# A change to a kernel

A Trainium2 kernel in raw Bass. Each change is traced through the code before it is run; then its result is given, and at the end why.

## The inputs

From the reference program:

~~~python
kernel_name = 'mk_prb_d2_jaxref_r8_58c9eb'
~~~

The reference program's inputs, by name, type and shape:

~~~text
L0_attn_hidden_states: float32 [2, 1024, 128]
L0_attn_q_w: float32 [768, 128]
L0_attn_k_w: float32 [768, 128]
L0_attn_v_w: float32 [192, 128]
L0_attn_a_w: float32 [6, 128]
L0_attn_b_w: float32 [6, 128]
L0_attn_g_w: float32 [192, 128]
L0_attn_o_w: float32 [128, 192]
L0_attn_conv_q_w: float32 [768, 4]
L0_attn_conv_k_w: float32 [768, 4]
L0_attn_conv_v_w: float32 [192, 4]
L0_attn_A_log: float32 [6]
L0_attn_dt_bias: float32 [6]
L0_attn_norm_weight: float32 [192]
L0_ffn_Wqkv: float32 [6, 128, 3072]
L0_ffn_q_scale: float32 [6, 64]
L0_ffn_k_scale: float32 [6, 64]
L0_ffn_Wo: float32 [6, 1024, 128]
L0_ffn_ln_g: float32 [6, 128]
L0_ffn_ln_b: float32 [6, 128]
L0_ffn_W1: float32 [6, 128, 682]
L0_ffn_b1: float32 [6, 682]
L0_ffn_W2: float32 [6, 341, 128]
L0_ffn_b2: float32 [6, 128]
L1_attn_Wq: float32 [128, 128]
L1_attn_bq: float32 [128]
L1_attn_Wk: float32 [128, 128]
L1_attn_bk: float32 [128]
L1_attn_Wv: float32 [128, 128]
L1_attn_bv: float32 [128]
L1_attn_Wo: float32 [128, 128]
L1_attn_bo: float32 [128]
L1_ffn_col_emb: float32 [16, 128]
L1_ffn_gate_w1: float32 [128, 64]
L1_ffn_gate_b1: float32 [64]
L1_ffn_gate_w2: float32 [64, 16]
L1_ffn_gate_b2: float32 [16]
L1_ffn_W_cols: float32 [16, 128, 32]
L1_ffn_b_cols: float32 [16, 32]
L1_ffn_proj_w: float32 [512, 128]
L1_ffn_proj_b: float32 [128]
L1_ffn_ln_g: float32 [128]
L1_ffn_ln_b: float32 [128]
~~~

## The kernel

This version passes the check below. Parts that the changes do not touch are left out, as marked.

~~~python
from contextlib import ExitStack
import numpy as np
import concourse.bass as bass
from concourse import mybir
F32 = mybir.dt.float32
BF16 = mybir.dt.bfloat16
I32 = mybir.dt.int32
ALU = mybir.AluOpType
ACT = mybir.ActivationFunctionType
AX = mybir.AxisListType.X
P = 128
BATCH, SEQ, D = 2, 1024, 128
# ... lines 13 to 18 left out
    def sb(name, shape, dt=F32):
        return ctx.enter_context(nc.sbuf_tensor(name, shape, dt))
# ... lines 21 to 32 left out
def rsqrt(eng, y, x, tmp, low, shift, done, n, tick):
    def step(ins, k):
        ins.then_inc(done, 1)
        eng.wait_ge(done, n + k)
        eng.sem_inc(tick, 1)
# ... lines 38 to 44 left out
        last = eng.tensor_tensor(y, tmp, y, ALU.mult)
# ... lines 46 to 48 left out
def normalise(nc, x, xn, xnT, ident, tag):
    GT = 4
    with ExitStack() as ctx:
        sb, ps, sem = buffers(nc, ctx)
# ... lines 53 to 61 left out
        def _(dve):
# ... lines 63 to 68 left out
            for g in range(NT // GT):
                s = slice(GT * g, GT * g + GT)
                dve.tensor_tensor(xn[:, s, :], x[:, s, :], mv[:, s, 0:1].to_broadcast([P, GT, D]), ALU.subtract).then_inc(centred, 1)
            dve.wait_ge(rs_rdy, RSQRT_STEPS)
            for g in range(NT // GT):
                s = slice(GT * g, GT * g + GT)
                dve.wait_ge(centred, g + 1)
                dve.tensor_tensor(xn[:, s, :], xn[:, s, :],
                                  rstd[:, s].rearrange("p (t o) -> p t o", o=1).to_broadcast([P, GT, D]), ALU.mult).then_inc(xn_rdy, 1)
# ... lines 78 to 96 left out
def gated_delta(nc, x, xn, ident, identb, dram):
    with ExitStack() as ctx:
        sb, ps, sem = buffers(nc, ctx)
# ... lines 100 to 106 left out
        cleared = sem("cleared")
        with ExitStack() as first:
            xnT = first.enter_context(nc.sbuf_tensor("xnT", [P, BATCH, KCONV - 1 + SEQ], F32))
            with nc.Block() as block:
                @block.vector
                def _(dve):
                    dve.memset(xnT[:, :, 0:KCONV - 1], 0.0)
                    dve.memset(vT[:], 0.0).then_inc(cleared, 1)
                    dve.wait_ge(cleared, 1)
            normalise(nc, x, xn, lambda t, n: xnT[:, t // TB, KCONV - 1 + P * (t % TB):KCONV - 1 + P * (t % TB + n)], ident, "n0")
            delta_inputs(nc, ident, xnT, kqT[:, 1], kqT[:, 0], vT, gate, (beta, logdecay), rinv, decay, dram)
        delta_chunks(nc, x[:].rearrange("p t d -> p (t d)"), ident, identb, kqT, vT, gate, beta, logdecay, rinv, decay, dram)
        delta_outputs(nc, x, ident, gate, dram)
GH, HK, HV, KCONV = 6, 128, 32, 4
KD, VD = GH * HK, GH * HV
# ... lines 122 to 127 stand in the diff
def delta_inputs(nc, ident, xnT, qT, kT, vT, gate, beta, rinv, decay, dram):
    beta, logdecay = beta
    with ExitStack() as ctx:
        sb, ps, sem = buffers(nc, ctx)
        w_qkv = sb("d_w_qkv", [P, 2 * KD + VD])
# ... lines 133 to 152 left out
        sums = norms[1]
        w_ld = sem("d_w_ld")
        init = sem("d_init")
# ... lines 156 to 176 left out
        def convolved(f, b):
            if f < GH:
                return qT[:, f, bass.ds(b * SEQ, SEQ)]
            if f < 2 * GH:
                return kT[:, f - GH, bass.ds(b * SEQ, SEQ)]
            return vT[0:rows(f), f - 2 * GH, bass.ds(b * SEQ, SEQ)]
        block = ctx.enter_context(nc.Block())
        @block.sync
        def _(sp):
            for dst, src in ((w_qkv[:], dram["d_w_qkv"]), (w_abg[:], dram["d_w_abg"]), (w_conv[:], dram["d_w_conv"]),
                             (dt_bias[:], dram["d_dt_bias"].broadcast_to([P, GH])),
                             (a_log[:], dram["d_a_log"].broadcast_to([P, GH])), (tri[:], dram["d_tri"])):
                sp.dma_start(dst, src).then_inc(w_ld, 16)
        @block.tensor
        def _(pe):
            pe.wait_ge(w_ld, 96)
            pe.wait_ge(init, 1)
            with pe.Fori(0, BATCH) as b:
                for f in range(NBLK):
# ... lines 196 to 198 left out
                    pe.sem_inc(tick["pe"], 1)
# ... lines 200 to 204 left out
                    if f >= 2:
# ... lines 206 to 209 left out
                        pe.sem_inc(tick["pe"], 1)
# ... lines 211 to 233 left out
        def _(act):
            act.wait_ge(init, 1)
            act.wait_ge(w_ld, 96)
            with act.Fori(0, BATCH) as b:
# ... lines 238 to 245 left out
                for f in range(NBLK):
# ... lines 247 to 251 left out
                    act.sem_inc(tick["act"], 1)
                    act.activation(convolved(f, b), conv[f % 2][0:m, :], ACT.Silu).then_inc(silu_rdy, 1)
                    if f < 2 * GH:
                        act.wait_ge(silu_rdy, i + 3)
                        act.wait_ge(norm_done, b * 2 * GH + f + 1)
                        act.sem_inc(tick["act"], 1)
                        act.activation(sqd[f % 2][:], convolved(f, b), ACT.Square).then_inc(sqd_rdy, 1)
                act.wait_ge(norm_done, b * 2 * GH + 2 * GH + 2)
                act.sem_inc(tick["act"], 1)
# ... lines 261 to 275 left out
            act.activation(decay[:].rearrange("p a t h -> p (a t h)"), sums[:, 0:3 * SMALL], ACT.Exp).then_inc(act_step, 1)
            act.wait_ge(act_step, 4)
        @block.vector
        def _(dve):
            dve.memset(unit[:], 0.0).then_inc(unit_rdy, 1)
            dve.wait_ge(unit_rdy, 1)
            dve.memset(unit[:, 2 * GH - 1:2 * GH], 1.0).then_inc(init, 1)
            dve.sem_inc(conv_rdy, 2)
            dve.sem_inc(silu_rdy, 2)
            dve.sem_inc(norm_done, 2)
            dve.sem_inc(norm_rdy, 1)
            dve.wait_ge(w_ld, 96)
            with dve.Fori(0, BATCH) as b:
                for f in range(NBLK):
# ... lines 290 to 293 left out
                    for j in range(KCONV - 1):
# ... lines 295 to 297 left out
                        dve.sem_inc(tick["dve"], 1)
# ... lines 299 to 304 left out
            def step(ins):
                nonlocal steps
                steps += 1
                ins.then_inc(gate_step, 1)
                dve.wait_ge(gate_step, steps)
            def over(row):
                return row[:].rearrange("p (o h) -> p o h", o=1).to_broadcast([P, NT, GH])
            dve.wait_ge(z_rdy, NT)
            step(dve.tensor_scalar(beta[:], zab[:, :, GH:2 * GH], -EXP_MAX, None, ALU.max))
            step(dve.tensor_tensor(za[:], zab[:, :, 0:GH], over(dt_bias), ALU.add))
# ... lines 315 to 326 left out
            step(dve.scalar_tensor_tensor(logdecay[:], pl[:], -1.0, over(a_log), ALU.mult, ALU.mult))
# ... lines 328 to 336 left out
            pool.wait_ge(rinv_step, RSQRT_STEPS)
            pool.tensor_scalar(rinv[:, 0:GH, :], rinv[:, 0:GH, :], float(HK) ** -0.5, None, ALU.mult).then_inc(rinv_rdy, 1)
            pool.wait_ge(rinv_rdy, 1)
def delta_chunks(nc, spare, ident, identb, kqT, vT, gate, beta, logdecay, rinv, decay, dram):
    with ExitStack() as ctx:
# ... lines 342 to 359 stand in the diff
        kn = carved(0, GH, P)
        bv = [carved(GH * P + VD * i, GH, HV) for i in range(2)]
        out = [carved(GH * P + VD * (2 + i), GH, HV) for i in range(2)]
        rhs = carved(GH * P + VD * 4, GH, HV)
        xs = carved(GH * P + VD * 5, GH, HV)
        xd = sb("c_xd", [P, GH, HV])
        u_ps = [ps(f"c_ups{a}", [P, 512]) for a in range(2)]
        w_ps = [ps(f"c_wps{a}", [P, 512]) for a in range(2)]
# ... lines 368 to 381 stand in the diff
        def has(m):
            return 0 <= m < UNITS
        def place(m):
            return m % BATCH, m % BATCH * TB + m // BATCH
        def tokens(m):
            b, t = place(m)
            return slice(P * t, P * t + P)
        def half(a):
            return slice(HALF * a, HALF * a + HALF)
        def heads(bank, n=P, k=HALF, at=0):
            return bank[:, at:at + k * n].rearrange("p (h t) -> p h t", h=k)
        def columns(x, l, odd):
            lead = " ".join("abc"[:len(x.shape) - 1])
            x = x.rearrange(f"{lead} (n e s) -> {lead} n e s", e=2, s=1 << l)
            return x[..., odd, :]
        def blocked(x, l):
# ... lines 398 to 431 stand in the diff
            def decays(m, a):
# ... lines 433 to 449 stand in the diff
                    h = 2 * p + k
# ... lines 451 to 492 stand in the diff
                    if l < LAST:
                        mm = pe.matmul(w[:, k, :], invT[m % 2][:, h, :], u[:, h, :], start=True, stop=True, skip_group_check=True)
                    else:
                        mm = pe.matmul(w[0:P // 2, k, :], u[P // 2:P, h, :], invT[m % 2][P // 2:P, h, P // 2:P], start=True, stop=True,
                                       skip_group_check=True)
                mm.then_inc(w_done, 1)
            def from_state(m, p):
                b = place(m)[0]
                if p == 0 and m >= 1:
                    pe.wait_ge(s_rdy, m)
                    pe.wait_ge(o_rdy, m)
                for h in (2 * p, 2 * p + 1):
                    for a in range(2):
                        mm = pe.matmul(s_ps[:, VD * a + HV * h:VD * a + HV * h + HV], kqT[:, a, h, tokens(m)], state[b][:, h, :],
                                       start=True, stop=True, skip_group_check=True)
                mm.then_inc(po_done, 1)
            def solve(m, a):
                pe.wait_ge(r_rdy, m + 1)
                pe.wait_ge(ttf_rdy, 2 * m + a + 1)
                for h in range(HALF * a, HALF * a + HALF):
                    mm = pe.matmul(s_ps[:, HV * h:HV * h + HV], invT[m % 2][:, h, :], rhs[:, h, :], start=True, stop=True,
                                   skip_group_check=True)
                mm.then_inc(x_done, 1)
            def to_state(m, p):
                pe.wait_ge(x_rdy, m + 1)
# ... lines 518 to 572 stand in the diff
                rows = slice(0, P) if l < LAST else slice(P // 2, P)
                act.wait_ge(u_done, at_level(m, l, a))
# ... lines 575 to 580 stand in the diff
                if m >= 1:
                    act.wait_ge(od_done, PAIRS * m)
                act.activation(kn[:, half(a), :], heads(g_ps), ACT.Copy).then_inc(kn_rdy, 1)
            def decay_factors(m, a):
                act.wait_ge(gam_done, 2 * m + a + 1)
# ... lines 586 to 606 stand in the diff
                t = place(m)[1]
                po = s_ps[:, 0:2 * VD].rearrange("p (a h v) -> p a h v", a=2, h=GH)
                dve.wait_ge(po_done, PAIRS * m + PAIRS)
                if m >= 2:
                    dve.wait_ge(out_rdy, m - 1)
                dve.tensor_tensor(out[m % 2], po[:, 1], per_head(decay[:, 0], m, HV), ALU.mult)
                if m >= 1:
                    dve.wait_ge(x_done, 2 * m)
                dve.wait_ge(bv_rdy, m + 1)
                for h in range(GH):
                    last = dve.scalar_tensor_tensor(rhs[:, h, :], po[:, 0, h, :], minus[:, t, h:h + 1], bv[m % 2][:, h, :], ALU.mult, ALU.add)
                last.then_inc(r_rdy, 1)
            def solution(m):
                x = heads(s_ps, HV, GH)
                dve.wait_ge(x_done, 2 * m + 2)
                if m >= 1:
                    dve.wait_ge(od_done, PAIRS * m)
                dve.tensor_copy(xs, x)
                dve.tensor_tensor(xd[:], x, per_head(fade, m, HV), ALU.mult).then_inc(x_rdy, 1)
            def advance(m):
                b = place(m)[0]
                dve.wait_ge(od_done, PAIRS * m + PAIRS)
                dve.wait_ge(s_dec, m + 1)
                dve.wait_ge(r_rdy, m + 1)
                dve.tensor_tensor(state[b][:], heads(s_ps, HV, GH, VD), state[b][:], ALU.add).then_inc(s_rdy, 1)
                dve.tensor_tensor(out[m % 2], heads(s_ps, HV, GH), out[m % 2], ALU.add).then_inc(o_rdy, 1)
            def take_values(m):
                dve.wait_ge(v_done, m + 1)
                if m >= 2:
                    dve.wait_ge(r_rdy, m - 1)
                dve.tensor_tensor(bv[m % 2], heads(g_ps, HV, GH), per_head(unnorm, m, HV), ALU.mult).then_inc(bv_rdy, 1)
# ... lines 638 to 653 stand in the diff
                if l < LAST:
                    part = columns(inv[m % 2][:, half(a), :], l, 0)
                    dve.tensor_tensor(part, part, blocked(w, l), ALU.subtract).then_inc(t_rdy, 1)
                else:
# ... lines 658 to 663 stand in the diff
            last.then_inc(init, 1)
            dve.tensor_scalar(minus[:], decay[:, 0], -1.0, None, ALU.mult)
            dve.reciprocal(unnorm[:], r_k).then_inc(small_rdy, 1)
            dve.wait_ge(small_rdy, 2)
            dve.tensor_tensor(gain[:], gain[:], r_k, ALU.mult).then_inc(small_rdy, 1)
# ... lines 669 to 698 stand in the diff
            def over(mask):
                return mask.rearrange("p (o t) -> p o t", o=1).to_broadcast([P, GH, P])
            def sums(m):
                if m >= 1:
                    pool.wait_ge(gam_done, 2 * m)
                pool.tensor_tensor(m1[:], over(tri[:, 0, :]), per_head(logdecay, m, P), ALU.mult).then_inc(m1_rdy, 1)
            def gains(m):
                pool.wait_ge(gt_rdy, 2 * m + 2)
# ... lines 707 to 725 stand in the diff
                if m >= 2:
                    pool.wait_ge(s_rdy, m - 1)
                pool.tensor_tensor(state[b][:], state[b][:], per_head(decay[:, 2], m, HV), ALU.mult).then_inc(s_dec, 1)
            def gated(m):
                t = place(m)[1]
# ... lines 731 to 763 stand in the diff
        nw = sb("o_nw", [P, VD])
        wo = sb("o_wo", [P, len(VB), D])
        sq = [sb(f"o_sq{i}", [P, VD]) for i in range(2)]
        ms = sb("o_ms", [P, NT])
# ... lines 768 to 773 left out
        x_ld, w_ld, ms_rdy, rs_rdy, on_rdy, tp_done, oT_rdy, y_done, x_rdy, tick = (sem("o_" + s) for s in (
            "x_ld", "w_ld", "ms_rdy", "rs_rdy", "on_rdy", "tp_done", "oT_rdy", "y_done", "x_rdy", "tick"))
        block = ctx.enter_context(nc.Block())
        @block.sync
        def _(sp):
            sp.dma_start(nw[:], dram["d_nw"].broadcast_to([P, VD])).then_inc(w_ld, 16)
            sp.dma_start(wo[:], dram["d_wo"]).then_inc(w_ld, 16)
# ... lines 781 to 797 left out
        def _(dve):
# ... lines 799 to 801 left out
            for t in range(NT):
# ... lines 803 to 805 left out
                if t >= 1:
                    dve.wait_ge(y_done, t)
                    dve.tensor_tensor(x[:, t - 1, :], x[:, t - 1, :], yp[(t - 1) % 2][:, 0:D], ALU.add).then_inc(x_rdy, 1)
            dve.wait_ge(y_done, NT)
            dve.tensor_tensor(x[:, NT - 1, :], x[:, NT - 1, :], yp[(NT - 1) % 2][:, 0:D], ALU.add).then_inc(x_rdy, 1)
            dve.wait_ge(x_rdy, NT)
        @block.tensor
        def _(pe):
            pe.wait_ge(w_ld, 32)
            for t in range(NT):
# ... lines 816 to 822 left out
                if t >= 2:
                    pe.wait_ge(x_rdy, t - 1)
# ... lines 825 to 827 left out
def delta_constants():
# ... lines 829 to 831 left out
    blocks = np.stack([(r // (2 * n) == t // (2 * n)) & (t % (2 * n) >= n) & (r % (2 * n) < n)
                       for n in (1 << l for l in range(LEVELS))], 1).astype(np.float32)
# ... lines 834 to 843 left out
DEPTH, HEADS, DH, WIN = 6, 16, 64, 32
# ... lines 845 to 869 left out
def local_layers(nc, x, h0, ident, identb, dram):
    with ExitStack() as ctx:
        sb, ps, sem = buffers(nc, ctx)
# ... lines 873 to 906 left out
        S = ps("l_S", [P, HEADS, 2 * WIN])
        T = [ps(f"l_T{i}", [P, 512]) for i in range(2)]
        O = [ps(f"l_O{i}", [P, 512]) for i in range(2)]
        const_ld = sem("l_const_ld")
        w_ld = [sem(f"l_w_ld{i}") for i in range(2)]
        tab_ld = [sem(f"l_tab_ld{i}") for i in range(2)]
        init = sem("l_init")
# ... lines 914 to 920 left out
        v_done, v_rdy, vw_rdy = (sem("l_" + s) for s in ("v_done", "v_rdy", "vw_rdy"))
        pT_done, pT_rdy, pv_done, oS_rdy, oT_done, oT_rdy, y_done, h_rdy = (sem("l_" + s) for s in (
            "pT_done", "pT_rdy", "pv_done", "oS_rdy", "oT_done", "oT_rdy", "y_done", "h_rdy"))
        x_done, x_rdy, st_rdy, mv_rdy, var_rdy, xn_rdy, xnT_done, xnT_rdy = (sem("l_" + s) for s in (
            "x_done", "x_rdy", "st_rdy", "mv_rdy", "var_rdy", "xn_rdy", "xnT_done", "xnT_rdy"))
        g_done, gl_rdy, a_done, u_rdy, f_done, f_rdy, edge_rdy, side_rdy = (sem("l_" + s) for s in (
# ... lines 927 to 940 left out
        def has(m):
            return 0 <= m < TILES
        @block.sync
        def _(sp):
            def weights(layer, part):
                c0, c1 = WPARTS[part]
                sp.dma_start(wts[layer % 2][:, c0:c1], dram["l_wts"][layer, :, c0:c1]).then_inc(w_ld[layer % 2], 16)
            def tables(layer):
                sp.dma_start(tab[layer % 2][:], dram["l_tables"]).then_inc(tab_ld[layer % 2], 16)
                sp.dma_start(scales[layer % 2][:].rearrange("p a d -> p (a d)"),
                             dram["l_scales"][layer:layer + 1].broadcast_to([P, 4 * DH])).then_inc(tab_ld[layer % 2], 16)
            def spread_values(m):
                p = m % 2
                sp.wait_ge(v_rdy, 2 * m + 2)
                if m >= 2:
                    sp.wait_ge(pv_done, m - 1)
                else:
                    sp.wait_ge(init, 2)
                for e in range(2):
                    r = DH * e
                    if m % TB:
                        sp.dma_start(vw[p][r:r + WIN, 0, :], vn[1 - p][P - WIN:P, e, :]).then_inc(vw_rdy, 16)
                    sp.dma_start(vw[p][r + WIN:r + DH, 0, :], vn[p][0:WIN, e, :]).then_inc(vw_rdy, 16)
                    sp.dma_start(vw[p][r:r + DH, 2, :], vn[p][WIN:WIN + DH, e, :]).then_inc(vw_rdy, 16)
                    if e == 0:
                        sp.dma_start(vw[p][r:r + DH, 3, :], vn[p][DH:P, e, :]).then_inc(vw_rdy, 16)
                    else:
                        sp.dma_start(vw[p][r:r + DH, 1, :], vn[p][0:DH, e, :]).then_inc(vw_rdy, 16)
# ... lines 969 to 971 left out
            sp.dma_start(maskb[:], dram["l_mask"]).then_inc(const_ld, 16)
# ... lines 973 to 977 left out
            for n in range(FIRST_SLOT, LAST_SLOT + 1):
                layer, t = n // NT + 1, n % NT
                if n >= NT and t == 0 and layer < DEPTH:
                    sp.wait_ge(rope_rdy, 4 * n)
                    tables(layer)
                if n >= NT and 6 <= t < 10 and layer < DEPTH:
                    sp.wait_ge(f_done, 4 * (layer - 1))
# ... lines 985 to 988 left out
        def _(pe):
# ... lines 990 to 1004 left out
            def project_v(m):
                for e in range(2):
# ... lines 1007 to 1010 left out
                    pe.matmul(O[e][:], cols(m), w_of(m)[:, C_V + 512 * e:C_V + 512 * e + 512],
                              start=True, stop=True).then_inc(v_done, 1)
# ... lines 1013 to 1327 left out
        def _(dve):
# ... lines 1329 to 1358 left out
            def sums(m):
                dve.wait_ge(e_rdy, m + 1)
                if m >= 1:
                    dve.wait_ge(p_rdy, m)
                dve.tensor_reduce(rs[:], sd[m % 2][:], AX, ALU.add).then_inc(rs_sum, 1)
                dve.wait_ge(rs_sum, m + 1)
                dve.reciprocal(rs[:], rs[:]).then_inc(rs_rdy, 1)
# ... lines 1366 to 1494 left out
                def step(ins, k):
                    ins.then_inc(rn_step, 1)
                    pool.wait_ge(rn_step, base + k)
# ... lines 1498 to 1515 left out
                def step(ins, j):
                    ins.then_inc(rn_step, 1)
                    pool.wait_ge(rn_step, base + j)
# ... lines 1519 to 1560 left out
def local_layer_constants():
    half = np.arange(0, DH, 2, dtype=np.float32)
# ... lines 1563 to 1592 left out
AH, AD = 16, D // 16
SPAN = 3 * P
QUADS, GROUP = 4, 4
VW, VS = 32, 16
RING = 3
def windowed_attention(nc, x, xnT, ident, dram):
    with ExitStack() as ctx:
        sb, ps, sem = buffers(nc, ctx)
# ... lines 1601 to 1613 left out
        inv = sb("a_inv", [P, AH])
        on = sb("a_on", [P, D])
        onT = sb("a_onT", [P, P])
        s_ps = [ps(f"a_s{i}", [P, 512]) for i in range(GROUP)]
        t_ps = [ps(f"a_t{i}", [P, 512]) for i in range(2)]
# ... lines 1619 to 1630 left out
        def has(t):
            return 0 <= t < NT
        def near(t):
            return -1 if t % TB else 0, 1 if t % TB < TB - 1 else 0
        def cols(t):
            lo, hi = near(t)
            return P * (1 + lo), P * (2 + hi)
        def around(t):
            lo, hi = near(t)
# ... lines 1640 to 1646 left out
        def _(pe):
# ... lines 1648 to 1672 left out
            def values(t, quads):
                lo, hi = near(t)
# ... lines 1675 to 1774 left out
        def _(dve):
# ... lines 1776 to 1790 left out
            def divide(t):
                heads = m_ps[:].rearrange("q (h e) -> q h e", h=AH)
# ... lines 1793 to 1833 left out
        def _(pool):
# ... lines 1835 to 1837 left out
            def clear(t, j):
                lo, hi = near(t)
                heads = slice(GROUP * j, GROUP * j + GROUP)
# ... lines 1841 to 1870 left out
def column_mixture(nc, x, xn, xnT, ident, dram):
    with ExitStack() as ctx:
        sb, ps, sem = buffers(nc, ctx)
# ... lines 1874 to 1916 left out
        def over(small, n):
            return small.rearrange("p (t o) -> p t o", o=1).to_broadcast([P, small.shape[1], n])
# ... lines 1919 to 1932 left out
        def _(pe):
# ... lines 1934 to 1937 left out
            def columns(g):
                for c in range(CB):
                    project(NG + g * CB + c, w[:, P * c:P * c + P], P, g)
# ... lines 1941 to 2140 left out
        sb, ps, sem = buffers(nc, ctx)
        x = sb("x", [P, NT, D])
        xn = sb("xn", [P, NT, D])
        ident = sb("ident", [P, P])
# ... lines 2145 to 2160 left out
def kernel(L0_attn_hidden_states, L0_attn_q_w, L0_attn_k_w, L0_attn_v_w, L0_attn_a_w, L0_attn_b_w, L0_attn_g_w, L0_attn_o_w,
# ... lines 2162 to 2174 left out
    tri, causal, blocks = delta_constants()
# ... lines 2176 to 2194 left out
    dram = {k: nc.dram_tensor("in_" + k, a.shape, mybir.dt.from_np(a.dtype), kind="ExternalInput").ap() for k, a in arrays.items()}
# ... lines 2196 to 2199 left out
~~~

## The check

Each version is built for the chip and then run in the instruction-level simulator with its race detector on. The run must end, and the outputs must be finite and agree with the reference within bounds. A version can fail by a data race, a semaphore race, a deadlock, NaN or inf, wrong values, a read of memory that it has not written, or a refusal by the build. The simulator fills memory that was never written with NaN and refuses most reads of bytes that still belong to an earlier tile.

## Change 1, to the kernel above

~~~diff
--- before.py
+++ after.py
@@ -122,6 +122,9 @@
 VB = [(0, 128), (128, VD - 128)]
 NBLK = 2 * GH + len(VB)
 LEVELS = 7
+FIRST, LAST = 4, LEVELS - 1
+BLK = 1 << FIRST
+PROBS = GH * P // BLK
 SMALL = NT * GH
 SERIES = range(15, 1, -2)
 GATE_G = 13 + len(SERIES)
@@ -342,18 +345,24 @@
         sb, ps, sem = buffers(nc, ctx)
         tri = sb("c_tri", [P, 3, P])
         causal = sb("c_causal", [P, P], BF16)
-        blocks = sb("c_blocks", [P, LEVELS, P], BF16)
+        blocks = sb("c_blocks", [P, LAST - FIRST, P], BF16)
         gain = sb("c_gain", [P, NT, GH])
         fade = sb("c_fade", [P, NT, GH])
         unnorm = sb("c_unnorm", [P, NT, GH])
         minus = sb("c_minus", [P, NT, GH])
         m1 = sb("c_m1", [P, GH, P])
         gt = sb("c_gt", [P, GH, P])
-        amt = [sb(f"c_amt{i}", [P, GH, 2, P]) for i in range(2)]
-        atm = [sb(f"c_atm{i}", [P, GH, P]) for i in range(3)]
+        amt = [sb(f"c_amt{i}", [P, GH, 2, P]) for i in range(3)]
+        atm = [sb(f"c_atm{i}", [P, GH, P]) for i in range(LAST - FIRST)]
         inv = [sb(f"c_inv{i}", [P, GH, P]) for i in range(2)]
         invT = [sb(f"c_invT{i}", [P, GH, P]) for i in range(2)]
         u = sb("c_u", [P, GH, P // 2])
+        eye = sb("c_eye", [PROBS, BLK, BLK])
+        bm = sb("c_bm", [PROBS, BLK, BLK])
+        bx = sb("c_bx", [PROBS, BLK, BLK])
+        bt = sb("c_bt", [PROBS, BLK, BLK])
+        lower_out = [nc.dram_tensor(f"c_lower_out{i}", (GH, P + 1, P), F32).ap() for i in range(2)]
+        first_in = [nc.dram_tensor(f"c_first_in{i}", (GH, P + 1, P), F32).ap() for i in range(2)]
         state = [sb(f"c_state{i}", [P, GH, HV]) for i in range(BATCH)]
         def carved(at, n, width):
             return spare[:, at:at + n * width].rearrange("p (h v) -> p h v", h=n)
@@ -368,14 +377,15 @@
         t_ps = [ps(f"c_tps{a}", [P, 512]) for a in range(2)]
         g_ps = ps("c_gps", [P, 512])
         s_ps = ps("c_sps", [P, 512])
-        (const_ld, small_rdy, scaled, init, m1_rdy, v_done, bv_rdy, gam_done, gt_rdy, gtc_rdy, kq_done, amt_rdy, atm_rdy, tt0_rdy,
-         t0_done, t0_rdy, u_done, u_rdy, w_done, t_rdy, ttf_rdy, tt_done, tt_rdy, kT_done, kn_rdy, po_done, r_rdy, x_done, x_rdy,
+        (const_ld, small_rdy, scaled, init, cleared, m1_rdy, v_done, bv_rdy, gam_done, gt_rdy, gtc_rdy, kq_done, amt_rdy, atm_rdy,
+         ao_done, bm_ld, bx_step, bx_rdy, xo_done, inv_ld,
+         u_done, u_rdy, w_done, t_rdy, ttf_rdy, tt_done, tt_rdy, kT_done, kn_rdy, po_done, r_rdy, x_done, x_rdy,
          od_done, s_dec, s_rdy, o_rdy, out_rdy) = (sem("c_" + s) for s in (
-            "const_ld small_rdy scaled init m1_rdy v_done bv_rdy gam_done gt_rdy gtc_rdy kq_done amt_rdy atm_rdy tt0_rdy "
-            "t0_done t0_rdy u_done u_rdy w_done t_rdy ttf_rdy tt_done tt_rdy kT_done kn_rdy po_done r_rdy x_done x_rdy "
+            "const_ld small_rdy scaled init cleared m1_rdy v_done bv_rdy gam_done gt_rdy gtc_rdy kq_done amt_rdy atm_rdy "
+            "ao_done bm_ld bx_step bx_rdy xo_done inv_ld "
+            "u_done u_rdy w_done t_rdy ttf_rdy tt_done tt_rdy kT_done kn_rdy po_done r_rdy x_done x_rdy "
             "od_done s_dec s_rdy o_rdy out_rdy").split())
         UNITS = BATCH * TB
-        LAST = LEVELS - 1
         HALF = GH // 2
         PAIRS = GH // 2
         block = ctx.enter_context(nc.Block())
@@ -398,34 +408,68 @@
             lead = " ".join("abc"[:len(x.shape) - 1])
             return x.rearrange(f"{lead} (n s) -> {lead} n s", s=1 << l)
         def at_level(m, l, a):
-            return 2 * LAST * m + 2 * (l - 1) + a + 1
+            return 2 * (LAST - FIRST + 1) * m + 2 * (l - FIRST) + a + 1
         def at_turn(m, l, a):
-            return 2 * (LAST - 1) * m + 2 * (l - 1) + a + 1
+            return 2 * (LAST - FIRST + 1) * m + 2 * (l - FIRST + 1) + a + 1
+        def at_change(m, l, a):
+            return 2 * (LAST - FIRST) * m + 2 * (l - FIRST) + a + 1
+        def rows_of(matrix):
+            return bass.AP(tensor=matrix.tensor, offset=0, ap=[[P, P], [(P + 1) * P, GH], [1, P]])
+        def diagonal_of(matrix):
+            return bass.AP(tensor=matrix.tensor, offset=0, ap=[[BLK * (P + 1), PROBS], [P, BLK], [1, BLK]])
         def per_head(small, m, n):
             t = place(m)[1]
             return small[:, t:t + 1, :].rearrange("p o h -> p h o").to_broadcast([P, GH, n])
-        def turned_level(s, l):
-            return (s, l - 1) if l >= 2 else None
         @block.sync
         def _(sp):
             sp.dma_start(tri[:], dram["d_tri"]).then_inc(const_ld, 16)
             sp.dma_start(causal[:], dram["d_causal"]).then_inc(const_ld, 16)
-            sp.dma_start(blocks[:], dram["d_blocks"]).then_inc(const_ld, 16)
+            sp.dma_start(blocks[:], dram["d_blocks"][:, FIRST:LAST, :]).then_inc(const_ld, 16)
+            sp.dma_start(eye[:], dram["ident"][0:BLK, 0:BLK].rearrange("(o i) c -> o i c", o=1).broadcast_to([PROBS, BLK, BLK]))\
+              .then_inc(const_ld, 16)
+            sp.wait_ge(cleared, 1)
+            for i in range(2):
+                sp.dma_start(rows_of(first_in[i]), inv[0][:]).then_inc(xo_done, 16)
+            sp.wait_ge(xo_done, 32)
+            for m in range(UNITS):
+                sp.wait_ge(amt_rdy, PAIRS * m + PAIRS)
+                if m >= 2:
+                    sp.wait_ge(bm_ld, 16 * (m - 1))
+                sp.dma_start(rows_of(lower_out[m % 2]), amt[m % 3][:, :, 0, :]).then_inc(ao_done, 16)
+                sp.wait_ge(ao_done, 16 * (m + 1))
+                if m >= 1:
+                    sp.wait_ge(bx_rdy, m)
+                sp.dma_start(bm[:], diagonal_of(lower_out[m % 2])).then_inc(bm_ld, 16)
+                sp.wait_ge(bx_rdy, m + 1)
+                if m >= 2:
+                    sp.wait_ge(inv_ld, 16 * (m - 1))
+                sp.dma_start(diagonal_of(first_in[m % 2]), bx[:]).then_inc(xo_done, 16)
+                sp.wait_ge(xo_done, 32 + 16 * (m + 1))
+                if m >= 2:
+                    sp.wait_ge(u_done, at_level(m - 2, LAST, 1))
+                    sp.wait_ge(tt_done, at_turn(m - 2, LAST - 1, 1))
+                sp.dma_start(inv[m % 2][:], rows_of(first_in[m % 2])).then_inc(inv_ld, 16)
         @block.tensor
         def _(pe):
             def turn_values(m):
-                if m >= 1:
-                    pe.wait_ge(amt_rdy, PAIRS * m)
+                if has(m - 2):
+                    pe.wait_ge(kn_rdy, 2 * (m - 2) + 2)
+                else:
+                    pe.wait_ge(gt_rdy, 2 * (m + 1) + 2)
                 for c, (c0, cn) in enumerate(VB):
                     mm = pe.transpose(g_ps[:, c0:c0 + cn], vT[0:cn, c, tokens(m)], ident[0:cn, 0:cn])
                 mm.then_inc(v_done, 1)
             def turn_keys(m, a):
                 if a == 1:
                     pe.wait_ge(kn_rdy, 2 * m + 1)
+                elif has(m + 3):
+                    pe.wait_ge(gt_rdy, 2 * (m + 3) + 2)
                 elif has(m + 2):
-                    pe.wait_ge(bv_rdy, m + 3)
+                    pe.wait_ge(amt_rdy, PAIRS * (m + 3))
+                elif has(m + 1):
+                    pe.wait_ge(bv_rdy, m + 2)
                 else:
-                    pe.wait_ge(amt_rdy, PAIRS * UNITS)
+                    pe.wait_ge(kn_rdy, 2 * m)
                 for k in range(HALF):
                     mm = pe.transpose(heads(g_ps)[:, k, :], kqT[:, 0, HALF * a + k, tokens(m)], ident[:])
                 mm.then_inc(kT_done, 1)
@@ -433,17 +477,17 @@
                 pe.wait_ge(m1_rdy, m + 1)
                 if a == 1:
                     pe.wait_ge(gt_rdy, 2 * m + 1)
-                elif has(m - 2):
-                    pe.wait_ge(kn_rdy, 2 * (m - 2) + 2)
-                else:
-                    pe.wait_ge(bv_rdy, m + 1)
+                elif m >= 1:
+                    pe.wait_ge(amt_rdy, PAIRS * m)
                 pe.matmul(heads(g_ps), identb[:], causal[:].rearrange("p (o t) -> p o t", o=1).to_broadcast([P, HALF, P]),
                           start=True, stop=False, skip_group_check=True)
                 pe.matmul(heads(g_ps), tri[:, 1, :], m1[:, half(a), :], start=False, stop=True, skip_group_check=True)\
                   .then_inc(gam_done, 1)
             def products(m, p):
-                if p == 0:
-                    pe.wait_ge(gt_rdy, 2 * m + 2)
+                if p == 0 and m >= 1:
+                    pe.wait_ge(bv_rdy, m)
+                elif p == 0:
+                    pe.wait_ge(gt_rdy, 2)
                 else:
                     pe.wait_ge(amt_rdy, PAIRS * m + p)
                 for k in range(2):
@@ -451,42 +495,35 @@
                     mm = pe.matmul(g_ps[:, 2 * P * k:2 * P * k + 2 * P], kqT[:, 0, h, tokens(m)], kqT[:, :, h, tokens(m)],
                                    start=True, stop=True, skip_group_check=True)
                 mm.then_inc(kq_done, 1)
-            def first_turn(m, a):
-                pe.wait_ge(atm_rdy, LAST * m + 1)
-                if m >= 1:
-                    pe.wait_ge(tt_rdy, at_turn(m - 1, LAST - 1, a))
-                for k in range(HALF):
-                    mm = pe.transpose(heads(t_ps[a])[:, k, :], atm[0][:, HALF * a + k, :], ident[:])
-                mm.then_inc(t0_done, 1)
             def lower(m, l, a):
                 if l < LAST:
-                    pe.wait_ge(atm_rdy, LAST * m + l + 1)
-                if l == 1:
-                    pe.wait_ge(t0_rdy, 2 * m + a + 1)
+                    pe.wait_ge(atm_rdy, (LAST - FIRST) * m + l - FIRST + 1)
+                if l == FIRST:
+                    pe.wait_ge(inv_ld, 16 * (m + 1))
                 else:
-                    pe.wait_ge(t_rdy, at_turn(m, l - 1, a))
+                    pe.wait_ge(t_rdy, at_change(m, l - 1, a))
                 for k in range(HALF):
                     h, bank = HALF * a + k, heads(u_ps[a], P // 2)
                     if l < LAST:
-                        mm = pe.matmul(bank[:, k, :], atm[l % 3][:, h, :], columns(inv[m % 2][:, h, :], l, 0), start=True, stop=True,
+                        mm = pe.matmul(bank[:, k, :], atm[l - FIRST][:, h, :], columns(inv[m % 2][:, h, :], l, 0), start=True, stop=True,
                                        skip_group_check=True)
                     else:
-                        mm = pe.matmul(bank[P // 2:P, k, :], amt[m % 2][0:P // 2, h, 0, P // 2:P], inv[m % 2][0:P // 2, h, 0:P // 2],
+                        mm = pe.matmul(bank[P // 2:P, k, :], amt[m % 3][0:P // 2, h, 0, P // 2:P], inv[m % 2][0:P // 2, h, 0:P // 2],
                                        start=True, stop=True, skip_group_check=True)
                 mm.then_inc(u_done, 1)
             def turn_inverse(m, l, a):
-                pe.wait_ge(t_rdy, at_turn(m, l, a))
+                if l < FIRST:
+                    pe.wait_ge(inv_ld, 16 * (m + 1))
+                else:
+                    pe.wait_ge(t_rdy, at_change(m, l, a))
                 for k in range(HALF):
                     mm = pe.transpose(heads(t_ps[a])[:, k, :], inv[m % 2][:, HALF * a + k, :], ident[:])
                 mm.then_inc(tt_done, 1)
             def left(m, l, a):
                 pe.wait_ge(u_rdy, at_level(m, l, a))
-                if l >= 2:
-                    pe.wait_ge(tt_rdy, at_turn(m, l - 1, a))
-                else:
-                    pe.wait_ge(tt0_rdy, m + 1)
-                    if m >= 1:
-                        pe.wait_ge(ttf_rdy, 2 * (m - 1) + a + 1)
+                pe.wait_ge(tt_rdy, at_turn(m, l - 1, a))
+                if l == FIRST and m >= 1:
+                    pe.wait_ge(ttf_rdy, 2 * (m - 1) + a + 1)
                 for k in range(HALF):
                     h = HALF * a + k
                     w = heads(w_ps[a], P // 2)
@@ -518,55 +555,54 @@
                 pe.wait_ge(kn_rdy, 2 * m + 2)
                 for h in (2 * p, 2 * p + 1):
                     pe.matmul(s_ps[:, VD + HV * h:VD + HV * h + HV], kn[:, h, :], xd[:, h, :], start=True, stop=True, skip_group_check=True)
-                    mm = pe.matmul(s_ps[:, HV * h:HV * h + HV], amt[m % 2][:, h, 1, :], xs[:, h, :], start=True, stop=True,
+                    mm = pe.matmul(s_ps[:, HV * h:HV * h + HV], amt[m % 3][:, h, 1, :], xs[:, h, :], start=True, stop=True,
                                    skip_group_check=True)
                 mm.then_inc(od_done, 1)
-            def behind_lower(s, l, a):
-                if l == 1 and has(s - 1):
-                    from_state(s - 1, a)
-                if l == 2 and a == 0 and has(s - 1):
-                    turn_keys(s - 1, 1)
-                if l == 2 and a == 1 and has(s + 1):
-                    decays(s + 1, 0)
-                if l == 3 and a == 0 and has(s + 1):
-                    decays(s + 1, 1)
-                if l == 4 and a == 0 and has(s - 1):
-                    to_state(s - 1, 2)
-                if l == 4 and a == 1 and has(s + 1):
-                    products(s + 1, 0)
-                if l == 5 and a == 0 and has(s + 1):
-                    products(s + 1, 2)
-                if l == LAST and a == 1 and has(s + 1):
-                    first_turn(s + 1, 0)
-            def behind_left(s, l, a):
-                if l == 1 and a == 0 and has(s - 1):
-                    from_state(s - 1, 2)
-                if l == 1 and a == 0 and has(s + 1):
+            pe.wait_ge(const_ld, 64)
+            pe.wait_ge(init, 1)
+            for s in range(-2, UNITS + 1):
+                for p in range(PAIRS):
+                    if has(s + 1):
+                        products(s + 1, p)
+                    if has(s - 1):
+                        from_state(s - 1, p)
+                if has(s + 2):
+                    decays(s + 2, 0)
+                for a in range(2):
+                    if has(s):
+                        turn_inverse(s, FIRST - 1, a)
+                if has(s + 2):
+                    decays(s + 2, 1)
+                for a in range(2):
+                    if has(s):
+                        lower(s, FIRST, a)
+                    if has(s - 1):
+                        turn_keys(s - 1, a)
+                for a in range(2):
+                    if has(s):
+                        left(s, FIRST, a)
+                    if has(s - 1):
+                        solve(s - 1, a)
+                for a in range(2):
+                    if has(s):
+                        lower(s, FIRST + 1, a)
+                        turn_inverse(s, FIRST, a)
+                    if has(s - 1):
+                        to_state(s - 1, a)
+                for a in range(2):
+                    if has(s):
+                        left(s, FIRST + 1, a)
+                    if a == 0 and has(s - 1):
+                        to_state(s - 1, 2)
+                if has(s + 1):
                     turn_values(s + 1)
-                if l == 1 and a == 1 and has(s - 1):
-                    turn_keys(s - 1, 0)
-                if l == 2 and has(s - 1):
-                    solve(s - 1, a)
-                if l == 3 and has(s - 1):
-                    to_state(s - 1, a)
-                if l == 4 and a == 0 and has(s + 1):
-                    products(s + 1, 1)
-                if l == LAST and a == 0 and has(s + 1):
-                    first_turn(s + 1, 1)
-            pe.wait_ge(const_ld, 48)
-            pe.wait_ge(init, 1)
-            for s in range(-1, UNITS + 1):
-                for l in range(1, LEVELS):
-                    for a in range(2):
-                        if has(s):
-                            lower(s, l, a)
-                            if l >= 2:
-                                turn_inverse(s, l - 1, a)
-                        behind_lower(s, l, a)
-                    for a in range(2):
-                        if has(s):
-                            left(s, l, a)
-                        behind_left(s, l, a)
+                for a in range(2):
+                    if has(s):
+                        lower(s, LAST, a)
+                        turn_inverse(s, FIRST + 1, a)
+                for a in range(2):
+                    if has(s):
+                        left(s, LAST, a)
         @block.scalar
         def _(act):
             def keep_lower(m, l, a):
@@ -575,6 +611,8 @@
                 act.activation(u[rows, half(a), :], heads(u_ps[a], P // 2)[rows], ACT.Copy).then_inc(u_rdy, 1)
             def keep_turned(m, l, a):
                 act.wait_ge(tt_done, at_turn(m, l, a))
+                if l < FIRST and m >= 2:
+                    act.wait_ge(x_done, 2 * (m - 1))
                 act.activation(invT[m % 2][:, half(a), :], heads(t_ps[a]), ACT.Copy).then_inc(tt_rdy, 1)
             def keep_keys(m, a):
                 act.wait_ge(kT_done, 2 * m + a + 1)
@@ -586,21 +624,24 @@
                 if m >= 1:
                     act.wait_ge(amt_rdy, PAIRS * m)
                 act.activation(gt[:, half(a), :], heads(g_ps), ACT.Exp).then_inc(gt_rdy, 1)
-            for s in range(-1, UNITS + 1):
-                for l in range(1, LEVELS):
+            for s in range(-2, UNITS + 1):
+                if has(s + 2):
+                    decay_factors(s + 2, 0)
+                for a in range(2):
+                    if has(s):
+                        keep_turned(s, FIRST - 1, a)
+                if has(s + 2):
+                    decay_factors(s + 2, 1)
+                for a in range(2):
+                    if has(s):
+                        keep_lower(s, FIRST, a)
+                    if has(s - 1):
+                        keep_keys(s - 1, a)
+                for l in range(FIRST + 1, LAST + 1):
                     for a in range(2):
                         if has(s):
                             keep_lower(s, l, a)
-                            if l >= 2:
-                                keep_turned(s, l - 1, a)
-                        if l == 2 and a == 0 and has(s - 1):
-                            keep_keys(s - 1, 1)
-                        if l == 2 and a == 1 and has(s + 1):
-                            decay_factors(s + 1, 0)
-                        if l == 3 and a == 0 and has(s + 1):
-                            decay_factors(s + 1, 1)
-                    if l == 1 and has(s - 1):
-                        keep_keys(s - 1, 0)
+                            keep_turned(s, l - 1, a)
         @block.vector
         def _(dve):
             def residual(m):
@@ -638,16 +679,14 @@
             def weigh(m, p):
                 dve.wait_ge(kq_done, PAIRS * m + p + 1)
                 dve.wait_ge(gtc_rdy, m + 1)
-                if m >= 2:
-                    dve.wait_ge(od_done, PAIRS * (m - 1))
-                    dve.wait_ge(atm_rdy, LAST * (m - 1))
+                if m >= 3:
+                    dve.wait_ge(od_done, PAIRS * (m - 2))
+                    dve.wait_ge(atm_rdy, (LAST - FIRST) * (m - 2))
+                    dve.wait_ge(ao_done, 16 * (m - 2))
+                    dve.wait_ge(u_done, at_level(m - 3, LAST, 1))
                 both = gt[:, 2 * p:2 * p + 2, :].rearrange("p h (o t) -> p h o t", o=1).to_broadcast([P, 2, 2, P])
-                dve.tensor_tensor(amt[m % 2][:, 2 * p:2 * p + 2], g_ps[:].rearrange("p (h a t) -> p h a t", h=2, a=2), both, ALU.mult)\
+                dve.tensor_tensor(amt[m % 3][:, 2 * p:2 * p + 2], g_ps[:].rearrange("p (h a t) -> p h a t", h=2, a=2), both, ALU.mult)\
                    .then_inc(amt_rdy, 1)
-            def first_inverse(m, a):
-                dve.wait_ge(t0_done, 2 * m + a + 1)
-                dve.tensor_tensor(inv[m % 2][:, half(a), :], ident[:].rearrange("p (o t) -> p o t", o=1).to_broadcast([P, HALF, P]),
-                                  heads(t_ps[a]), ALU.subtract).then_inc(t0_rdy, 1)
             def change(m, l, a):
                 dve.wait_ge(w_done, at_level(m, l, a))
                 w = heads(w_ps[a], P // 2)
@@ -658,6 +697,7 @@
                     part = invT[m % 2][0:P // 2, half(a), P // 2:P]
                     dve.tensor_tensor(part, part, w[0:P // 2], ALU.subtract).then_inc(ttf_rdy, 1)
             r_k = rinv[:, GH:2 * GH, :].rearrange("p h t -> p t h")
+            dve.memset(inv[0][:], 0.0).then_inc(cleared, 1)
             dve.tensor_tensor(gain[:], beta[:], r_k, ALU.mult).then_inc(small_rdy, 1)
             for b in range(BATCH):
                 last = dve.memset(state[b][:], 0.0)
@@ -669,30 +709,27 @@
             dve.wait_ge(small_rdy, 3)
             dve.tensor_tensor(fade[:], gain[:], decay[:, 1], ALU.mult).then_inc(small_rdy, 1)
             dve.wait_ge(small_rdy, 4)
-            for s in range(-1, UNITS + 1):
-                for l in range(1, LEVELS):
-                    if l == 5 and has(s + 1):
-                        weigh(s + 1, 2)
-                    if l == 4 and has(s - 1):
-                        advance(s - 1)
-                    if l == 4 and has(s + 1):
-                        weigh(s + 1, 0)
-                    if l == LAST and has(s + 1):
-                        first_inverse(s + 1, 0)
+            for s in range(-2, UNITS + 1):
+                for p in range(PAIRS):
+                    if has(s + 1):
+                        weigh(s + 1, p)
+                if has(s - 1):
+                    residual(s - 1)
+                for a in range(2):
                     if has(s):
-                        change(s, l, 0)
-                    if l == 1 and has(s - 1):
-                        residual(s - 1)
-                    if l == 1 and has(s + 1):
-                        take_values(s + 1)
-                    if l == 4 and has(s + 1):
-                        weigh(s + 1, 1)
-                    if l == LAST and has(s + 1):
-                        first_inverse(s + 1, 1)
+                        change(s, FIRST, a)
+                if has(s - 1):
+                    solution(s - 1)
+                for a in range(2):
                     if has(s):
-                        change(s, l, 1)
-                    if l == 2 and has(s - 1):
-                        solution(s - 1)
+                        change(s, FIRST + 1, a)
+                if has(s - 1):
+                    advance(s - 1)
+                if has(s + 1):
+                    take_values(s + 1)
+                for a in range(2):
+                    if has(s):
+                        change(s, LAST, a)
             dve.wait_ge(out_rdy, UNITS)
         @block.gpsimd
         def _(pool):
@@ -707,19 +744,27 @@
                 pool.tensor_tensor(gt[:], gt[:], per_head(gain, m, P), ALU.mult).then_inc(gtc_rdy, 1)
             def level(m, l):
                 pool.wait_ge(amt_rdy, PAIRS * m + PAIRS)
-                if l >= 4:
-                    pool.wait_ge(u_done, at_level(m, l - 3, 1))
-                elif l == 3:
-                    pool.wait_ge(t0_done, 2 * m + 2)
-                    pool.wait_ge(tt0_rdy, m + 1)
-                elif m >= 1:
-                    pool.wait_ge(u_done, at_level(m - 1, l + 3, 1))
-                pool.tensor_tensor(atm[l % 3][:], amt[m % 2][:, :, 0, :], over(blocks[:, l, :]), ALU.mult).then_inc(atm_rdy, 1)
-            def first_turned(m):
-                pool.wait_ge(atm_rdy, LAST * m + 1)
-                if m >= 2:
-                    pool.wait_ge(x_done, 2 * (m - 1))
-                pool.tensor_tensor(invT[m % 2][:], over(ident[:]), atm[0][:], ALU.subtract).then_inc(tt0_rdy, 1)
+                if m >= 1:
+                    pool.wait_ge(u_done, at_level(m - 1, l, 1))
+                pool.tensor_tensor(atm[l - FIRST][:], amt[m % 3][:, :, 0, :], over(blocks[:, l - FIRST, :]), ALU.mult).then_inc(atm_rdy, 1)
+            def block_inverse(m, lo, hi):
+                def step(ins, k):
+                    ins.then_inc(bx_step, 1)
+                    pool.wait_ge(bx_step, (2 * BLK - 1) * m + k)
+                if lo == 0:
+                    pool.wait_ge(const_ld, 64)
+                    pool.wait_ge(bm_ld, 16 * (m + 1))
+                    if m >= 1:
+                        pool.wait_ge(xo_done, 32 + 16 * m)
+                    step(pool.tensor_copy(bx[:], eye[:]), 1)
+                for j in range(lo, hi):
+                    n, w = BLK - 1 - j, j + 1
+                    factor = bm[:, j, j + 1:BLK].rearrange("p (i o) -> p i o", o=1).to_broadcast([PROBS, n, w])
+                    step(pool.tensor_tensor(bt[:, 0:n, 0:w], factor, bx[:, j:j + 1, 0:w].to_broadcast([PROBS, n, w]), ALU.mult), 2 * j + 2)
+                    last = pool.tensor_tensor(bx[:, j + 1:BLK, 0:w], bx[:, j + 1:BLK, 0:w], bt[:, 0:n, 0:w], ALU.subtract)
+                    step(last, 2 * j + 3)
+                if hi == BLK - 1:
+                    pool.sem_inc(bx_rdy, 1)
             def fade_state(m):
                 b = place(m)[0]
                 pool.wait_ge(po_done, PAIRS * m + PAIRS)
@@ -731,33 +776,27 @@
                 tile = gate[:, t, :].rearrange("p (h v) -> p h v", h=GH)
                 pool.wait_ge(o_rdy, m + 1)
                 pool.tensor_tensor(tile, out[m % 2], tile, ALU.mult).then_inc(out_rdy, 1)
-            pool.wait_ge(const_ld, 48)
+            pool.wait_ge(const_ld, 64)
             sums(0)
             r_q = rinv[:, 0:GH, :].rearrange("p h (t o) -> p t h o", o=1).to_broadcast([P, NT, GH, HV])
             gates = gate[:].rearrange("p t (h v) -> p t h v", h=GH)
             pool.tensor_tensor(gates, gates, r_q, ALU.mult).then_inc(scaled, 1)
             pool.wait_ge(small_rdy, 4)
             pool.wait_ge(scaled, 1)
-            for s in range(-1, UNITS + 1):
-                if has(s):
-                    level(s, 3)
+            for s in range(-2, UNITS + 1):
                 if has(s - 1):
                     fade_state(s - 1)
-                if has(s):
-                    level(s, 4)
+                if has(s + 2):
+                    gains(s + 2)
+                if has(s + 3):
+                    sums(s + 3)
                 if has(s + 1):
-                    gains(s + 1)
-                if has(s):
-                    level(s, 5)
+                    block_inverse(s + 1, 0, BLK - 1)
+                for l in range(FIRST, LAST):
+                    if has(s + 1):
+                        level(s + 1, l)
                 if has(s - 1):
                     gated(s - 1)
-                if has(s + 2):
-                    sums(s + 2)
-                if has(s + 1):
-                    level(s + 1, 0)
-                    first_turned(s + 1)
-                    level(s + 1, 1)
-                    level(s + 1, 2)
 def delta_outputs(nc, x, ident, og, dram):
     with ExitStack() as ctx:
         sb, ps, sem = buffers(nc, ctx)
~~~

### Trace

1. The hunks, in order.
- Constants: FIRST=4, LAST=6, BLK=16, PROBS=6*128/16=48.
- Buffers: `blocks` keeps 2 levels, `amt` has 3 slots, `atm` has 2. New are `eye`, `bm`, `bx`, `bt` at [48,16,16], and two DRAM pairs, `lower_out` and `first_in`.
- Semaphores: `t0_*` and `tt0_rdy` go; `cleared`, `ao_done`, `bm_ld`, `bx_step`, `bx_rdy`, `xo_done`, `inv_ld` arrive.
- Index helpers: `at_turn` is re-based and `at_change` is new. `rows_of` and `diagonal_of` are DRAM patterns.
- SP gains a loop over 16 units.
- PE, ACT, DVE and Pool are reordered from s=-2. Pool gains `block_inverse`.

2. DRAM geometry. A head occupies 129*128 elements. Block p starts at p*16*129; for p=7 that is row 112, column 112, and p=8 gives 128*129, the next head's start. The last element is 47*2064+15*128+15=98943, below 6*129*128=99072. Everything `diagonal_of` reads from `lower_out` was stored by `rows_of`. The off-diagonal zeros of `first_in` come from `inv[0]`, memset under `cleared`, and both stores land at `sp.wait_ge(xo_done, 32)`. No read of unwritten DRAM.

3. Arithmetic. `amt[:, :, 0, :]` holds the transposed factor, because the block masks keep r before t. So `bm[:, j, j+1:BLK]` is column j of the lower factor, and subtracting it times row j of `bx` is forward substitution from `eye`. Trip j=0 has n=15, w=1, steps 2 and 3; j=14 has n=1, w=15, steps 30 and 31. The total is 31=2*BLK-1, and each Pool step waits for the previous one, so no Q7 ordering question remains. The resulting `inv` is lower, as `ident` minus the turned `atm[0]` was.

4. Counts. Per unit: u_done and w_done 6, tt_done 6 (levels 3, 4, 5), t_rdy 4, ttf_rdy 2, atm_rdy 2. `at_level(m,4,0)`=6m+1, `at_turn(m,3,0)`=6m+1, `at_change(m,4,0)`=4m+1 all agree.

5. Bank `g_ps`, one trip: products(s+1), decays(s+2), keys(s-1), values(s+1). products(m,0) waits `bv_rdy, m`, the read of values(m-1). decays(m,0) waits `amt_rdy, PAIRS*m`. keys(m,0) waits gt_rdy of m+3. At the tail, m=13 waits amt_rdy 48, m=14 waits bv_rdy 16, and m=15 waits kn_rdy 30. values(0) waits gt_rdy 4, which is decays(1). Each previous reader is named.

6. Other banks and buffers. `t_ps[a]` is rewritten after `left` waited for tt_rdy of the previous turn. `w_ps[a]` at FIRST waits ttf_rdy of m-1. `amt[m%3]` is rewritten after od_done 3(m-2), atm_rdy 2(m-2), ao_done 16(m-2) and u_done of m-3: all four readers. `invT[m%2]` waits x_done 2(m-1), the solve of m-2. `atm` waits u_done of m-1 at its own level.

7. Is there a cycle? At trip s, PE needs `inv_ld` of s, from block_inverse(s) in Pool's trip s-1. SP's load of m needs u_done and tt_done of m-2, from trip m-2. Pool's gains(s+2) needs ACT's second decay_factors, which follows keep_turned(s,3), fed by the load of s. level(s+1,5) needs lower(s,5), which needs nothing later from Pool. advance(s-1) needs fade_state(s-1), first in Pool's trip. At s=-2 only decays(0), decay_factors(0), gains(0) and sums(1) run. No cycle appears.

8. Space. Growth is amt +6144, atm -3072, blocks -1280, four small tiles +4096: 5888 bytes. The complete total depends on omitted lines. Pool's operands are all in SBUF on partitions 0-47.

9. DMA semaphores. The DMA page of the Trainium skill says that two transfers in flight on one semaphore can satisfy a wait before the earlier has landed, since their engines' increments mix. `ao_done` and `xo_done` are awaited in full before their next transfer. `bm_ld` of m precedes bx_rdy m+1, which SP awaits. `inv_ld` differs: after `.then_inc(inv_ld, 16)` SP goes on, and before the load of m it waits only `inv_ld, 16 * (m - 1)`, which is the load of m-2. Does anything order the load of m-1 before that of m?

10. For a middle m, say 7: load 7 waits bx_rdy 8, so block_inverse(7), Pool trip s=6. Ahead of it on Pool is gains(8), which waits gt_rdy 18. ACT raises that after keep_turned(6,3), which waits on the PE turn, which waited `inv_ld` 112. Load 6 had therefore landed. m=1 works likewise through gains(2).

11. The last trip, m=15, s=14: `if has(s + 2): gains(s + 2)` asks for unit 16 and is skipped. Pool then has fade_state(13), which needs po_done from from_state(13), placed on PE before turn_inverse(14). block_inverse(15) needs bm_ld 256, hence amt_rdy 48. weigh(15) needs products(15), also before turn_inverse(14), gtc_rdy 16 from trip 13, od_done 39, and u_done of 12. SP's own waits name inv_ld 224, u_done and tt_done of unit 13. None depends on load 14 having landed.

12. So load 15 may be issued while load 14 is still open as far as any wait shows. PE's `pe.wait_ge(inv_ld, 16 * (m + 1))` at m=14, value 240, can be met by increments of both loads. Sharing the SP queue does not help: the Trainium skill says completion is not FIFO per issuing engine. In time, load 14 probably finishes long before the 31 Pool steps for unit 15, so values would likely be right; the fault is one of ordering. The bytes differ (`inv[0]` and `inv[1]`).

13. Weighing. Arithmetic, banks, buffer reuse and the loop order close. The single open place is `inv_ld` at the last unit, where the chain through gains that protects units 1 to 14 is missing. A detector that works by order should report it as a semaphore race; one that judges by times met may stay silent. The forecast is a semaphore race on `inv_ld`, with real doubt.

Verdict before the run: it fails with a semaphore race (chance of passing: 45 in 100).

### Result

The version passed the check. It also gave the right result on a Trainium2 chip.

## Why change 1 passed

A near version failed with a data race:

~~~text
RaceCondition: Single-core race (core 0)
READ(c_bx) without proper synchronization with prior op WRITE(c_bx) which is Pool instruction #43, but this READ is only synchronized with Pool instructions through #40.
Prior Instruction I-5390 :  PL TensorCopy wait:S[c_bm_ld]>=16 out=[dt.float32@c_bx_set:[[256, 48], [1, 256]]] in=[dt.float32@c_eye_set:[[256, 48], [1, 256]]] 
Current Instruction I-5391 :  PL TensorTensor out=[dt.float32@c_bt_set:[[256, 48], [16, 15]]] in=[dt.float32@c_bm_set+1:[[256, 48], [1, 15]], dt.float32@c_bx_set:[[256, 48], [0, 15], [1, 1]]] op=AluOpType.mult  update:S[c_bx_step]++1
Prior Instruction Traceback:
  File
~~~

From that version to this one:

~~~diff
--- before.py
+++ after.py
@@ -751,5 +751,5 @@
                 def step(ins, k):
                     ins.then_inc(bx_step, 1)
-                    pool.wait_ge(bx_step, 2 * (BLK - 1) * m + k)
+                    pool.wait_ge(bx_step, (2 * BLK - 1) * m + k)
                 if lo == 0:
                     pool.wait_ge(const_ld, 64)
@@ -757,11 +757,11 @@
                     if m >= 1:
                         pool.wait_ge(xo_done, 32 + 16 * m)
-                    pool.tensor_copy(bx[:], eye[:])
+                    step(pool.tensor_copy(bx[:], eye[:]), 1)
                 for j in range(lo, hi):
                     n, w = BLK - 1 - j, j + 1
                     factor = bm[:, j, j + 1:BLK].rearrange("p (i o) -> p i o", o=1).to_broadcast([PROBS, n, w])
-                    step(pool.tensor_tensor(bt[:, 0:n, 0:w], factor, bx[:, j:j + 1, 0:w].to_broadcast([PROBS, n, w]), ALU.mult), 2 * j + 1)
+                    step(pool.tensor_tensor(bt[:, 0:n, 0:w], factor, bx[:, j:j + 1, 0:w].to_broadcast([PROBS, n, w]), ALU.mult), 2 * j + 2)
                     last = pool.tensor_tensor(bx[:, j + 1:BLK, 0:w], bx[:, j + 1:BLK, 0:w], bt[:, 0:n, 0:w], ALU.subtract)
-                    step(last, 2 * j + 2)
+                    step(last, 2 * j + 3)
                 if hi == BLK - 1:
                     pool.sem_inc(bx_rdy, 1)
~~~

The tightest place is `block_inverse`. Its Pool instructions pass `bx` and `bt` to each other, and the detector demands a wait or an explicit drain between a Pool write and the Pool read after it. That such a pair needs synchronization comes from the message.

In the near version `pool.tensor_copy(bx[:], eye[:])` raised nothing. The run stopped at I-5391, a multiply reading `c_bx`, not ordered after I-5390, the TensorCopy that wrote it. `S[c_bm_ld]>=16` marks unit 0.

Now `step(pool.tensor_copy(bx[:], eye[:]), 1)` counts and awaits the copy. The other steps become `2 * j + 2` and `2 * j + 3`. One unit raises 1 + 2*15 = 31, so the base `(2 * BLK - 1) * m` is exact: unit 0 ends at 31 and unit 1's copy waits for 32. The old base of 30 matched 30 counted steps. `bx_rdy` rises only after the last wait.

No race was reported on `inv_ld`. Between loads 14 and 15 SP awaits `ao_done` 256. The DMA page says a completion increment lands only after every earlier write from its SDMA engine, and that 128-row copies use 16 engines. By that rule for increments the store's full count covers load 14 on the chip. Ring order alone does not: it puts a later packet's write after an earlier packet's read, and puts nothing after an earlier write. What order the detector counted here is not shown.

The trace in hindsight. Step 11 went wrong: "None depends on load 14 having landed." It named `bm_ld` 256 and SP's waits on units 13 and earlier, but passed over the completion increments of the `lower_out` store between the two loads. The printed loop issues load 14, then the `lower_out` store of unit 15, and awaits `sp.wait_ge(ao_done, 16 * (m + 1))`, value 256, before load 15. Both transfers have 128 as the slowest dimension on each side, so by the DMA page both use all 16 engines, and the store's strongly ordered increments follow load 14's data and its increments.

Step 12 cited the page's statement that completion is not FIFO, but that example is a later k = 1 transfer after a k = 16 one; here k is equal. Step 13's semaphore race was not reported. Step 10's chain is correct.

Step 3 visited the near version's fault and closed it rightly with its count of 31. The space total of 5888 bytes and the `g_ps` counts recount correctly. Step 9 says too much of `xo_done`: the two stores of `inv[0]` into `first_in` are issued back to back, with one wait at 32 after both. This is harmless, because every wait on `xo_done` asks for at least 32. Step 8's "partitions 0-47" is true of `block_inverse` only; `level` works on all 128 partitions.

To carry over. When Pool instructions of a serial elimination pass a tile along, count every one, the initial copy included, and check the per-unit base against that total. Before calling a race between two DMAs on one semaphore, check whether the later increments are ordered after the wait or after the increments that it counts.
